# A change to a kernel

A Trainium2 kernel in raw Bass. Each change is traced through the code before it is run; then its result is given, and at the end why.

## The inputs

From the reference program:

~~~python
kernel_name = 'mk_seq_postln_d1_jaxref_r8_45a0e1'
~~~

The reference program's inputs, by name, type and shape:

~~~text
L0_attn_x: float32 [2, 1024, 128]
L0_attn_w_qkv: float32 [128, 384]
L0_attn_q_scale: float32 [8]
L0_attn_k_scale: float32 [8]
L0_attn_w_proj: float32 [128, 128]
L0_attn_b_proj: float32 [128]
L0_ffn_w1_w: float32 [512, 128]
L0_ffn_w1_s: float32 [512]
L0_ffn_w2_w: float32 [512, 128]
L0_ffn_w2_s: float32 [512]
L0_ffn_h1_w: float32 [512, 512]
L0_ffn_h1_s: float32 [512]
L0_ffn_h2_w: float32 [512, 512]
L0_ffn_h2_s: float32 [512]
L0_ffn_w3_w: float32 [128, 512]
L0_ffn_w3_s: float32 [128]
~~~

## The kernel

This version passes the check below. Parts that the changes do not touch are left out, as marked.

~~~python
from contextlib import ExitStack
import numpy as np
import concourse.bass as bass
from concourse import mybir
F32 = mybir.dt.float32
F32R = mybir.dt.float32r
BF16 = mybir.dt.bfloat16
I32 = mybir.dt.int32
ALU = mybir.AluOpType
ACT = mybir.ActivationFunctionType
AX = mybir.AxisListType
P = 128
BATCH, SEQ, DIM = 2, 1024, 128
HEADS, HD = 16, 8
TOK = BATCH * SEQ
HID = 512
CH = 512
NCH = TOK // CH
TILES = CH // P
HG = 4
NG = HEADS // HG
KT = SEQ // P
# ... lines 23 to 39 stand in the diff
    eng.wait_ge(sem, count)
def build(nc, x_t, x_n, w_qkv, cols, scale_rows, bias, w_proj, w1, w2, h1, h2, w3, cosines, sines, means, eye, out):
    ctx = ExitStack()
    with ctx:
        def sb(name, shape, dt):
            return ctx.enter_context(nc.sbuf_tensor(name, shape, dt))
        def sem(name):
            return ctx.enter_context(nc.semaphore(name))
        q_scr = nc.dram_tensor("q_scr", [HEADS, 5 * HD, TOK], BF16).ap()
        k_scr = nc.dram_tensor("k_scr", [HEADS, 3 * HD, TOK], BF16).ap()
        m_scr = nc.dram_tensor("m_scr", [PARTS, HEADS, TOK], BF16).ap()
        xT = sb("xT", [P, TOK], F32)
        xb = sb("xb", [P, NCH * TILES, P], F32)
        wq = sb("wq", [P, 5 * P], F32)
        col = sb("col", [P, NCOL], F32)
        rope = sb("rope", [P, 4 * CH], F32)
        cosT, sinT = rope[:, 0:SEQ], rope[:, SEQ:2 * SEQ]
        attnT, yT = rope[:, 0:CH], rope[:, CH:2 * CH]
        x1, yo = (rope[:, i * CH:(i + 1) * CH].rearrange("p (t c) -> p t c", t=TILES) for i in (2, 3))
        mean8 = sb("mean8", [P, P], F32)
        ident = sb("ident", [P, P], F32)
        bias_b = sb("bias_b", [P, P], F32)
        wp = sb("wp", [P, P], F32)
        srow = sb("srow", [1, 2 * HD], F32)
        flags = sb("flags", [1, 4], F32)
        flags_i = sb("flags_i", [1, 2], I32)
# ... lines 66 to 71 stand in the diff
        va = sb("va", [P, 2, KT, HG, VW], F32)
        v_all = sb("v_all", [P, BATCH, NG, KT, HG, VW], F32)
        probs = sb("probs", [P, 4, HG, CH], F32)
        parts = sb("parts", [P, 2, PARTS, 2 * CH], BF16)
        oT = sb("oT", [P, 2, CH], F32)
        rden = sb("rden", [P, TILES, HG], F32)
        attn = sb("attn", [P, TILES, P], F32)
        r1 = sb("r1", [P, TILES, P], F32)
        stats = sb("stats", [P, TILES, 6], F32)
# ... lines 81 to 84 left out
        W1, W2, H1, H2, W3 = 0, HID, 2 * HID, 2 * HID + HM * HID, 2 * HID + 2 * HM * HID
        ffn = sb("ffn", [P, 3 * HM * CH], F32)
        w_raw = ffn[:, 0:NW]
        pre_a = ffn[:, 0:HM * CH]
        pre_b = ffn[:, HM * CH:2 * HM * CH]
        act_o = ffn[:, 2 * HM * CH:3 * HM * CH]
        w_hi = sb("w_hi", [P, NW], F32R)
        w_lo = sb("w_lo", [P, NW], F32R)
        x_hi = sb("x_hi", [P, CH], F32R)
        x_lo = sb("x_lo", [P, CH], F32R)
        g_hi = sb("g_hi", [P, HM, CH], F32R)
        g_lo = sb("g_lo", [P, HM, CH], F32R)
        prep = probs[:].rearrange("p a h q -> p (a h q)")
        W2K = 2 * CH
        sq, lnv, rinv, rot_a, rot_b, hn, res = (prep[:, i * W2K:(i + 1) * W2K] for i in range(7))
        MT = HG * KT
        a_flat = attn[:].rearrange("p t c -> p (t c)")
        neg_max, max_res, max_parts = a_flat[:, 0:MT], a_flat[:, MT:2 * MT], a_flat[:, 2 * MT:5 * MT]
# ... lines 103 to 109 stand in the diff
        in_small = sem("in_small")
        in_res = sem("in_res")
        in_ffn = sem("in_ffn")
        zeros_set = sem("zeros_set")
# ... lines 114 to 119 stand in the diff
        sq_done = sem("sq_done")
        var_ready = sem("var_ready")
        ln_done = sem("ln_done")
        rinv_done = sem("rinv_done")
        rot_done = sem("rot_done")
        h_done = sem("h_done")
        p1_done = sem("p1_done")
        res_done = sem("res_done")
        p2_done = sem("p2_done")
        p3_done = sem("p3_done")
        v_evac = sem("v_evac")
        scr_out = [sem("scr_out0"), sem("scr_out1")]
        aug_in = [sem("aug_in0"), sem("aug_in1")]
        qk_ready = sem("qk_ready")
        exp_done = sem("exp_done")
        pv_done = sem("pv_done")
        o_copied = sem("o_copied")
        mix_ready = sem("mix_ready")
        mix_free = sem("mix_free")
# ... lines 139 to 141 left out
        x1_ready = sem("x1_ready")
        xs_ready = sem("x_split_ready")
        pre_ready = sem("pre_ready")
        act_done = sem("act_done")
        g_ready = sem("g_split_ready")
        yT_ready = sem("yT_ready")
        y_ready = sem("y_ready")
        stored = sem("stored")
        yo_free = sem("yo_free")
        w_split = sem("w_split")
# ... lines 152 to 157 stand in the diff
        max_taken = sem("max_taken")
        max_split = sem("max_split")
        max_turned = sem("max_turned")
        max_rows = sem("max_rows")
        max_stored = sem("max_stored")
# ... lines 163 to 169 stand in the diff
            for t in range(2):
                sp.dma_start(xT[:, t * CH:(t + 1) * CH], x_t[:, t * CH:(t + 1) * CH]).then_inc(in_x[t], 16)
            sp.dma_start(col[:], cols).then_inc(in_small, 16)
            sp.dma_start(mean8[:], means).then_inc(in_small, 16)
# ... lines 174 to 176 left out
            for t in range(2, NCH):
                sp.dma_start(xT[:, t * CH:(t + 1) * CH], x_t[:, t * CH:(t + 1) * CH]).then_inc(in_x[t], 16)
            sp.dma_start(ident[:], eye).then_inc(in_res, 16)
# ... lines 180 to 193 left out
            def load_group(c, g, first=False):
# ... lines 195 to 203 left out
                sp.dma_start(qa[MROW:MROW + PARTS, slot],
                             m_scr[:, HG * g:HG * g + HG, bass.ds(c * CH, CH)]).then_inc(aug_in[slot], 16)
                vw = KT * HG * VW
                sp.dma_start(va[:, slot].rearrange("p k h v -> p (k h v)"),
                             v_all[:].rearrange("p b g k h v -> p (b g k h v)")[:, bass.ds(b * NG * vw + g * vw, vw)]).then_inc(aug_in[slot], 16)
            def load_for_max(n, b, g):
                sp.wait_ge(max_split, n + 1)
                for s in range(PARTS):
                    sp.dma_start(ka[24 * s:24 * s + 24, 0],
                                 k_scr[bass.ds(HG * g, HG), 0:24, bass.ds(b * SEQ, SEQ)].rearrange("h r t -> r h t")).then_inc(max_in, 16)
                    for i in range(2):
                        sp.dma_start(qa[24 * s:24 * s + 24, i],
                                     q_scr[bass.ds(HG * g, HG), HD * s:HD * s + 24, bass.ds(b * SEQ + i * CH, CH)].rearrange("h r t -> r h t")).then_inc(max_in, 16)
# ... lines 217 to 223 stand in the diff
            with sp.If(wide == 1):
                store_parts(2)
                store_parts(3)
                sp.wait_ge(scr_out[0], 256)
                sp.wait_ge(scr_out[1], 256)
                with sp.Fori(0, BATCH) as b:
                    with sp.Fori(0, NG) as g:
                        n = NG * b + g
# ... lines 232 to 245 left out
            for src, at in ((w1, W1), (w2, W2), (w3, W3)):
# ... lines 247 to 249 left out
                else:
                    sp.dma_start(w_raw[:, at:at + HID], src).then_inc(in_ffn, 16)
            for src, at in ((h1, H1), (h2, H2)):
                sp.dma_start(w_raw[:, at:at + HM * HID].rearrange("p (k o) -> p k o", k=HM),
                             src.rearrange("(k p) o -> p k o", p=P)).then_inc(in_ffn, 16)
            load_group(0, 2)
            load_group(0, 3)
            sp.wait_ge(v_evac, 4)
            sp.wait_ge(scr_out[0], 256)
            sp.wait_ge(scr_out[1], 256)
            with sp.Fori(1, NCH) as c:
                for g in range(NG):
# ... lines 262 to 271 stand in the diff
                pool.wait_ge(var1, n + 1)
                pool.tensor_tensor(rs[:], ve[:], mhalf[:], ALU.pow).then_inc(rstd, 1)
            def finish(c):
                rsqrt(2 * c)
                rsqrt(2 * c + 1)
                pool.wait_ge(y_ready, c + 1)
                pool.dma_start(out.rearrange("(t p) c -> p t c", p=P)[:, bass.ds(c * TILES, TILES), :], yo).then_inc(stored, 16)
                pool.wait_ge(stored, 16 * (c + 1))
                pool.nop().then_inc(yo_free, 1)
            pool.nop().then_inc(yo_free, 1)
# ... lines 282 to 284 left out
        def _(pe):
            def prepare(t):
# ... lines 287 to 293 left out
                for i in range(TILES):
                    mm = pe.matmul(ps[:, 6 + t % 2, i * P:(i + 1) * P], xT[:, t * CH + i * P:t * CH + (i + 1) * P],
                                   wq[:, 4 * P:5 * P], start=True, stop=True)
                mm.then_inc(v_proj, 1)
                pe.wait_ge(sq_done, t + 1)
                wait(pe, ln_done, t)
                for i in range(2):
                    mm = pe.matmul(ps[:, 4 + i, :], mean8[:], sq[:, i * CH:(i + 1) * CH], start=True, stop=True)
                mm.then_inc(var_ready, 1)
            def logits(c, step, pair):
                g, kt = divmod(step, KT)
                slot = g % 2
# ... lines 306 to 312 stand in the diff
                mm.then_inc(qk_ready, 1)
            def values(c, step):
# ... lines 315 to 331 stand in the diff
                for i in range(TILES):
# ... lines 333 to 346 stand in the diff
            def x_transpose(base, c):
                bank = mix(base)
                pe.wait_ge(x1_ready, c + 1)
                for i in range(TILES):
                    mm = pe.transpose(bank[:, i * P:(i + 1) * P], x1[:, i, :], ident[:])
                mm.then_inc(mix_ready, 1)
            def split_products(bank, terms, passes):
                todo = [(w, x) for w_hl, x_hl in terms for w in w_hl[:1 + (passes > 2)] for x in x_hl]
                for i, (w, x) in enumerate(todo):
                    mm = pe.matmul(bank, w, x, start=(i == 0), stop=(i == len(todo) - 1))
# ... lines 357 to 375 stand in the diff
                pe.wait_ge(yT_ready, c + 1)
# ... lines 377 to 425 stand in the diff
                prepare(t)
# ... lines 427 to 440 stand in the diff
                    mm.then_inc(max_logits, 1)
                pe.wait_ge(max_split, n + 2)
                pe.transpose(ps[0:PARTS * MT, MIX_BANK, 0:P], max_parts, ident[:]).then_inc(max_turned, 1)
            pe.wait_ge(bound_flag, 1)
            wide = pe.value_load(flags_i[0:1, 0:1], min_val=0, max_val=1)
            with pe.If(wide == 1):
                with pe.Fori(0, BATCH * NG) as n:
                    row_maxima(n)
                pe.wait_ge(max_rows, BATCH * NG)
            chunk(0, 0)
            bank = mix(0)
            pe.wait_ge(w_split, 1)
            pe.matmul(bank[0:1, 0:1], ve[:, 0:1], ones_c[:], start=True, stop=True).then_inc(mix_ready, 1)
            pe.wait_ge(lo_flag, 1)
            low = pe.value_load(flags_i[0:1, 1:2], min_val=0, max_val=1)
            with pe.If(low == 0):
                later_chunks(2)
            with pe.If(low == 1):
# ... lines 459 to 481 stand in the diff
                    u = 2 * step + pair
                    act.wait_ge(qk_ready, 64 * c + u + 1)
# ... lines 484 to 501 stand in the diff
            def link(ins, base):
# ... lines 503 to 512 stand in the diff
            link(ins, 0)
            link(nc.vector.tensor_scalar(flags[:, 2:3], flags[:, 0:1], flags[:, 1:2], HD ** 0.5, ALU.mult, ALU.mult), 0)
            link(nc.vector.tensor_scalar(flags[:, 3:4], flags[:, 2:3], LOGIT_BOUND, None, ALU.is_gt), 0)
# ... lines 516 to 574 stand in the diff
                nc.vector.memset(ve[:], 0.0)
                for i in range(TILES):
                    ins = nc.vector.bn_aggr(mv[:, i, :], stats[:, i, :])
                link(ins, cb)
                nc.vector.tensor_scalar(ve[:], mv[:, :, 1], EPS_LN, None, ALU.add).then_inc(var1, 1)
            def scale_rows_of(n, src, dst):
                dve.wait_ge(rstd, n)
                for i in range(TILES):
                    ins = nc.vector.tensor_scalar(dst[:, i, :], src[:, i, :], mv[:, i, 0:1], rs[:, i:i + 1],
                                                  ALU.subtract, ALU.mult)
                return ins
# ... lines 586 to 663 stand in the diff
            def row_maxima(n):
                for u in range(MT):
                    dve.wait_ge(max_logits, MT * n + u + 1)
                    ins = nc.vector.tensor_reduce(neg_max[:, u:u + 1], s_tile(u).rearrange("p a q -> p (a q)"), AX.X, ALU.max, negate=True)
                    ins.then_inc(max_taken, 1)
                dve.wait_ge(max_taken, MT * (n + 1))
                src = neg_max
                for i in range(PARTS):
                    max_link(nc.vector.tensor_copy(part16, src), n, 2 * i + 1)
# ... lines 673 to 675 left out
                    else:
                        nc.vector.tensor_copy(max_parts[:, i * MT:(i + 1) * MT], part16).then_inc(max_split, 1)
                    src = max_res
                dve.wait_ge(max_turned, n + 1)
                nc.vector.tensor_copy(max_row, ps[0:PARTS * MT, MIX_BANK, 0:P]).then_inc(max_rows, 1)
                dve.wait_ge(max_stored, 16 * PARTS * (n + 1))
            wide = dve.value_load(flags_i[0:1, 0:1], min_val=0, max_val=1)
            with dve.If(wide == 1):
                dve.nop().then_inc(max_split, 1)
                with dve.Fori(0, BATCH * NG) as n:
                    row_maxima(n)
            dve.wait_ge(in_ffn, 80)
# ... lines 688 to 708 stand in the diff
    a = {k.split("_", 1)[1]: np.ascontiguousarray(v) for k, v in inputs.items()}
    x = a["attn_x"].reshape(TOK, DIM)
    swap = (np.arange(DIM) // HD) * HD + (np.arange(DIM) + HD // 2) % HD
    w = a["attn_w_qkv"]
    w_q, w_k, w_v = w[:, :DIM], w[:, DIM:2 * DIM], w[:, 2 * DIM:]
    d_of = np.arange(DIM) % HD
    q_s, k_s = a["attn_q_scale"][d_of], a["attn_k_scale"][d_of]
    by_tile = lambda s: s.reshape(HM, P).T
    half = HD // 2
# ... lines 718 to 724 left out
        "cols": np.concatenate([by_tile(a["ffn_w1_s"]), by_tile(a["ffn_w2_s"]), by_tile(a["ffn_h1_s"]), by_tile(a["ffn_h2_s"]),
                                a["ffn_w3_s"][:, None], q_s[:, None], q_s[swap][:, None], k_s[:, None], k_s[swap][:, None]], axis=1),
# ... lines 727 to 743 left out
~~~

## The check

Each version is built for the chip and then run in the instruction-level simulator with its race detector on. The run must end, and the outputs must be finite and agree with the reference within bounds. A version can fail by a data race, a semaphore race, a deadlock, NaN or inf, wrong values, a read of memory that it has not written, or a refusal by the build. The simulator fills memory that was never written with NaN and refuses most reads of bytes that still belong to an earlier tile.

## Change 1, to the kernel above

~~~diff
--- before.py
+++ after.py
@@ -23,17 +23,25 @@
 STEPS = NG * KT
 PARTS = 3
 MROW = PARTS * PARTS * HD
-KROWS = 96
+KROWS = P
 HM = HID // P
 VW = HD + 1
 EPS_RMS, EPS_LN = 1e-6, 1e-5
 LOGIT_BOUND = 60.0
 MIX_FIRST = 4
-MIX_CHUNK = 26
-CHAIN_CHUNK = 13
+MIX_CHUNK = 25
+CHAIN_CHUNK = 23
 C_S1, C_S2, C_H1, C_H2, C_W3 = 0, 4, 8, 12, 16
 C_Q, C_QS, C_K, C_KS = 17, 18, 19, 20
 NCOL = 21
+WARM = 20
+SLOTS = 2 * STEPS
+UP_SLOTS = (14, 15, 16, 17, 18, 20, 21, 22)
+GATE_STEPS = (8, 9, 11, 12)
+GATE_SLOTS = (18, 20, 23, 25)
+HIDDEN_SLOTS = ((28, 30, 32, 34), (40, 42, 44, 46))
+GELU_STEPS = (17, 23)
+O_SLOTS = (19, 35, 51)
 def wait(eng, sem, count):
     if isinstance(count, int) and count <= 0:
         return
@@ -66,6 +74,7 @@
         eps_c = sb("eps_c", [P, 1], F32)
         ones_c = sb("ones_c", [P, 1], F32)
         mhalf = sb("mhalf", [P, TILES], F32)
+        warm = sb("warm", [P, CH], BF16)
         zero16 = sb("zero16", [PARTS * HEADS, CH], BF16)
         ka = sb("ka", [KROWS, 2, HG, SEQ], BF16)
         qa = sb("qa", [KROWS, 2, HG, CH], BF16)
@@ -103,7 +112,7 @@
         max_row = oT[0:PARTS * MT, 0, 0:P // 2].bitcast(BF16)
         part16 = oT[:, 1, 0:MT // 2].bitcast(BF16)
         ps = ctx.enter_context(nc.psum_tensor("ps", [P, 8, CH], F32))
-        S_BANK, O_BANK, MIX_BANK = 0, 4, 6
+        O_BANK, MIX_BANK = 6, 7
         in_w = sem("in_w")
         in_x = [sem(f"in_x{t}") for t in range(NCH)]
         in_rope = sem("in_rope")
@@ -114,6 +123,9 @@
         consts = sem("consts")
         v_ones = sem("v_ones")
         rows_set = sem("rows_set")
+        half_set = sem("half_set")
+        o_rows_set = sem("o_rows_set")
+        warm_set = sem("warm_set")
         shift_zero = sem("shift_zero")
         qk_proj = sem("qk_proj")
         v_proj = sem("v_proj")
@@ -152,6 +164,10 @@
         lo_flag = sem("lo_flag")
         res_add = sem("res_add")
         chain = sem("chain")
+        last_up = sem("last_up")
+        last_hidden = sem("last_hidden")
+        last_act = sem("last_act")
+        last_split = sem("last_split")
         bound_flag = sem("bound_flag")
         max_in = sem("max_in")
         max_logits = sem("max_logits")
@@ -163,7 +179,7 @@
         max_chain = sem("max_chain")
         block = ctx.enter_context(nc.Block())
         def s_tile(u):
-            return ps[:, S_BANK + 2 * (u % 2):S_BANK + 2 * (u % 2) + 2, :]
+            return ps[:, 2 * (u % 3):2 * (u % 3) + 2, :]
         @block.sync
         def _(sp):
             sp.dma_start(wq[:], w_qkv).then_inc(in_w, 16)
@@ -217,7 +233,7 @@
             store_parts(0)
             store_parts(1)
             sp.wait_ge(v_ones, 1)
-            sp.wait_ge(rows_set, 1)
+            sp.wait_ge(rows_set, 2)
             sp.wait_ge(shift_zero, 16 * NCH)
             sp.wait_ge(bound_flag, 1)
             wide = sp.value_load(flags_i[0:1, 0:1], min_val=0, max_val=1)
@@ -262,10 +278,19 @@
                     load_group(c, g)
         @block.gpsimd
         def _(pool):
-            pool.memset(zero16[:], 0.0).then_inc(zeros_set, 1)
-            pool.memset(mhalf[:], -0.5)
-            pool.memset(va[:], 1.0)
             pool.memset(v_all[:], 1.0).then_inc(v_ones, 1)
+            pool.memset(zero16[:].bitcast(F32), 0.0).then_inc(zeros_set, 1)
+            pool.memset(mhalf[:], -0.5).then_inc(half_set, 1)
+            two_ones = float(np.array([0x3F803F80], np.uint32).view(np.float32)[0])
+            pool.wait_ge(v_ones, 1)
+            pool.wait_ge(zeros_set, 1)
+            pool.wait_ge(half_set, 1)
+            pool.memset(ka[64:P].rearrange("p s h t -> p (s h t)").bitcast(F32), two_ones).then_inc(rows_set, 1)
+            pool.memset(qa[64:P].rearrange("p s h t -> p (s h t)").bitcast(F32), 0.0).then_inc(rows_set, 1)
+            pool.wait_ge(rows_set, 2)
+            for t in range(NCH):
+                pool.wait_ge(p2_done, t + 1)
+                pool.tensor_tensor(parts[:, t % 2, 2, :], res, parts[:, t % 2, 1, :], ALU.subtract).then_inc(p3_done, 1)
             pool.wait_ge(in_res, 64)
             pool.tensor_tensor(xb[:], xb[:], bias_b[:, None, :].to_broadcast([P, NCH * TILES, P]), ALU.add).then_inc(res_add, 1)
             def rsqrt(n):
@@ -306,7 +331,7 @@
                 if kt == 0 and pair == 0:
                     pe.wait_ge(aug_in[slot], 128 * (2 * c + g // 2 + 1))
                 u = 2 * step + pair
-                wait(pe, exp_done, 64 * c + u - 1)
+                wait(pe, exp_done, 64 * c + (u - 2 if u >= 3 else (0, -2, -1)[u]) if u >= 3 or not isinstance(c, int) else 0)
                 for i in range(2):
                     h = 2 * pair + i
                     mm = pe.matmul(s_tile(u)[:, i, :], ka[:, slot, h, kt * P:(kt + 1) * P], qa[:, slot, h, :], start=True, stop=True)
@@ -315,17 +340,17 @@
                 g, kt = divmod(step, KT)
                 pe.wait_ge(exp_done, 64 * c + 2 * step + 2)
                 if kt == 0:
-                    wait(pe, o_copied, 4 * c + g - 1)
+                    wait(pe, o_copied, 4 * c + g)
                 for h in range(HG):
-                    mm = pe.matmul(ps[32 * h:32 * h + VW, O_BANK + g % 2, :], va[:, g % 2, kt, h, :], probs[:, step % 4, h, :],
+                    mm = pe.matmul(ps[32 * h:32 * h + VW, O_BANK, :], va[:, g % 2, kt, h, :], probs[:, step % 4, h, :],
                                    start=(kt == 0), stop=(kt == KT - 1))
                 mm.then_inc(pv_done, 1)
             use = [0, 0]
             def mix(base):
                 n = use[1]
                 use[1] += 1
-                wait(pe, mix_free, base + n - 1)
-                return ps[:, MIX_BANK + (n + use[0]) % 2, :]
+                wait(pe, mix_free, base + n)
+                return ps[:, MIX_BANK, :]
             def o_transpose(base, c, g):
                 bank = mix(base)
                 pe.wait_ge(o_copied, 4 * c + g + 1)
@@ -333,14 +358,12 @@
                     mm = pe.transpose(bank[:, i * P:(i + 1) * P], oT[:, g % 2, i * P:(i + 1) * P], ident[:])
                 mm.then_inc(mix_ready, 1)
             def project(base, c, stage):
-                if stage < 2:
-                    bank = mix(base)
+                bank = mix(base)
+                if stage == 0:
                     pe.wait_ge(attn_ready, 4 * c + 4)
-                    for i in range(2):
-                        mm = pe.transpose(bank[:, i * P:(i + 1) * P], attn[:, 2 * stage + i, :], ident[:])
+                    for i in range(TILES):
+                        mm = pe.transpose(bank[:, i * P:(i + 1) * P], attn[:, i, :], ident[:])
                 else:
-                    pe.wait_ge(mix_free, base + use[1])
-                    bank = mix(base)
                     for i in range(TILES):
                         mm = pe.matmul(bank[:, i * P:(i + 1) * P], attnT[:, i * P:(i + 1) * P], wp[:], start=True, stop=True)
                 mm.then_inc(mix_ready, 1)
@@ -357,19 +380,19 @@
                 mm.then_inc(mix_ready, 1)
             def w_at(col0):
                 return w_hi[:, col0:col0 + P], w_lo[:, col0:col0 + P]
-            def up(base, c, m, passes):
-                for w in (W1, W2):
-                    bank = mix(base)
-                    pe.wait_ge(xs_ready, c + 1)
-                    split_products(bank, [(w_at(w + m * P), (x_hi[:], x_lo[:]))], passes)
+            def up(base, c, i, passes):
+                m, w = i // 2, (W1, W2)[i % 2]
+                bank = mix(base)
+                pe.wait_ge(xs_ready, c + 1)
+                split_products(bank, [(w_at(w + m * P), (x_hi[:], x_lo[:]))], passes)
             def hidden(base, c, layer, m, passes):
                 bank = mix(base)
-                pe.wait_ge(g_ready, 3 * c + 1 + layer)
+                pe.wait_ge(g_ready, 6 * c + HM + layer)
                 w = (H1, H2)[layer]
                 split_products(bank, [(w_at(w + k * HID + m * P), (g_hi[:, k, :], g_lo[:, k, :])) for k in range(HM)], passes)
             def down(base, c, passes):
                 bank = mix(base)
-                pe.wait_ge(g_ready, 3 * c + 3)
+                pe.wait_ge(g_ready, 6 * c + HM + 2)
                 split_products(bank, [(w_at(W3 + k * P), (g_hi[:, k, :], g_lo[:, k, :])) for k in range(HM)], passes)
             def y_transpose(base, c):
                 bank = mix(base)
@@ -377,49 +400,81 @@
                 for i in range(TILES):
                     mm = pe.transpose(bank[:, i * P:(i + 1) * P], yT[:, i * P:(i + 1) * P], ident[:])
                 mm.then_inc(mix_ready, 1)
-            def ffn_at(base, c, step, passes):
-                if step == 1:
+            def ffn_at(base, c, slot, passes):
+                if slot == 3:
                     o_transpose(base, c, NG - 1)
-                if step == 2:
+                if slot == 5:
                     project(base, c, 0)
+                if slot == 7:
                     project(base, c, 1)
-                if step == 3:
-                    project(base, c, 2)
-                if step == 6:
+                if slot == 12:
                     x_transpose(base, c)
-                if 8 <= step < 12:
-                    up(base, c, step - 8, passes)
-                if 16 <= step < 20:
-                    hidden(base, c, 0, step - 16, passes)
-                if 23 <= step < 27:
-                    hidden(base, c, 1, step - 23, passes)
-                if step == 30:
+                if slot in UP_SLOTS:
+                    up(base, c, UP_SLOTS.index(slot), passes)
+                for layer in range(2):
+                    if slot in HIDDEN_SLOTS[layer]:
+                        hidden(base, c, layer, HIDDEN_SLOTS[layer].index(slot), passes)
+                if slot == 53:
                     down(base, c, passes)
-                if step == 31:
+                if slot == 57:
                     y_transpose(base, c)
             def chunk(c, passes):
                 base = 0 if passes == 0 else MIX_CHUNK * (c - 1) + MIX_FIRST
-                use[0], use[1] = (0, 0) if passes == 0 else (MIX_FIRST, 0)
+                use[1] = 0
                 for step in range(STEPS):
                     logits(c, step, 0)
+                    if passes:
+                        ffn_at(base, c - 1, 2 * step, passes)
                     logits(c, step, 1)
                     if step:
                         values(c, step - 1)
                     elif passes:
                         values(c - 1, STEPS - 1)
                     if passes:
-                        ffn_at(base, c - 1, step, passes)
-                    if step in (KT + 1, 2 * KT + 1, 3 * KT + 1):
-                        o_transpose(base, c, step // KT - 1)
+                        ffn_at(base, c - 1, 2 * step + 1, passes)
+                    if 2 * step + 1 in O_SLOTS:
+                        o_transpose(base, c, O_SLOTS.index(2 * step + 1))
+            def last_layer(done, bank0, w, rows, cols, passes, inputs):
+                for k in range(rows):
+                    inputs(k)
+                    for m in range(cols):
+                        terms = [(a, x) for a in w_at(w + (k * HID if cols > 1 else k * P) + m * P)[:1 + (passes > 2)]
+                                 for x in (g_hi[:, k, :], g_lo[:, k, :])]
+                        for i, (a, x) in enumerate(terms):
+                            mm = pe.matmul(ps[:, bank0 + m, :], a, x, start=(k == 0 and i == 0),
+                                           stop=(k == rows - 1 and i == len(terms) - 1))
+                        if k == rows - 1:
+                            mm.then_inc(done, 1)
+            def last_chunk(passes):
+                base, c = MIX_CHUNK * (NCH - 1) + MIX_FIRST, NCH - 1
+                use[1] = 0
+                values(c, STEPS - 1)
+                o_transpose(base, c, NG - 1)
+                project(base, c, 0)
+                project(base, c, 1)
+                x_transpose(base, c)
+                pe.wait_ge(xs_ready, c + 1)
+                for m in range(HM):
+                    for i, w in enumerate((W1, W2)):
+                        terms = [(a, x) for a in w_at(w + m * P)[:1 + (passes > 2)] for x in (x_hi[:], x_lo[:])]
+                        for j, (a, x) in enumerate(terms):
+                            mm = pe.matmul(ps[:, 2 * m + i, :], a, x, start=(j == 0), stop=(j == len(terms) - 1))
+                    mm.then_inc(last_up, 1)
+                last_layer(last_hidden, 0, H1, HM, HM, passes, lambda k: pe.wait_ge(last_split, max(k, 1) + 1))
+                last_layer(last_hidden, HM, H2, HM, HM, passes, lambda k: pe.wait_ge(last_split, HM + k + 1))
+                last_layer(mix_ready, MIX_BANK - 7, W3, HM, 1, passes, lambda k: pe.wait_ge(last_split, 2 * HM + k + 1))
+                pe.wait_ge(yT_ready, c + 1)
+                for i in range(TILES):
+                    mm = pe.transpose(ps[:, MIX_BANK, i * P:(i + 1) * P], yT[:, i * P:(i + 1) * P], ident[:])
+                mm.then_inc(mix_ready, 1)
             def later_chunks(passes):
                 with pe.Fori(1, NCH) as c:
                     chunk(c, passes)
                     assert use[1] == MIX_CHUNK
-                base = MIX_CHUNK * (NCH - 1) + MIX_FIRST
-                use[0], use[1] = MIX_FIRST, 0
-                values(NCH - 1, STEPS - 1)
-                for step in range(STEPS):
-                    ffn_at(base, NCH - 1, step, passes)
+                last_chunk(passes)
+            pe.wait_ge(warm_set, 1)
+            for _ in range(WARM):
+                pe.matmul(ps[:, MIX_BANK, :], warm[:, 0:P], warm[:], start=True, stop=True)
             pe.wait_ge(in_w, 16)
             pe.wait_ge(in_small, 48)
             for t in range(NCH):
@@ -427,14 +482,14 @@
             pe.wait_ge(rot_done, NCH)
             pe.wait_ge(ln_done, NCH)
             pe.wait_ge(v_evac, NCH)
-            pe.wait_ge(rows_set, 2)
+            pe.wait_ge(o_rows_set, 1)
             pe.wait_ge(in_res, 64)
             def row_maxima(n):
                 pe.wait_ge(max_in, 144 * (n + 1))
                 for u in range(MT):
                     h, t = divmod(u, KT)
-                    if u >= 2:
-                        pe.wait_ge(max_taken, MT * n + u - 1)
+                    if u >= 3:
+                        pe.wait_ge(max_taken, MT * n + u - 2)
                     for i in range(2):
                         mm = pe.matmul(s_tile(u)[:, i, :], qa[:, t // TILES, h, (t % TILES) * P:(t % TILES + 1) * P],
                                        ka[:, 0, h, i * CH:(i + 1) * CH], start=True, stop=True)
@@ -459,23 +514,42 @@
                 later_chunks(4)
         @block.scalar
         def _(act):
+            act.preload_act_table_set("natural_log_exp_and_others")
             act.wait_ge(consts, 1)
+            def part(i, t):
+                if i == 0:
+                    act.wait_ge(h_done, t + 1)
+                    if t >= 2:
+                        act.wait_ge(scr_out[t % 2], 128)
+                    nc.scalar.copy(parts[:, t % 2, 0, :], hn).then_inc(p1_done, 1)
+                else:
+                    act.wait_ge(res_done, t + 1)
+                    nc.scalar.copy(parts[:, t % 2, 1, :], res).then_inc(p2_done, 1)
             for t in range(NCH):
                 act.wait_ge(qk_proj, t + 1)
                 wait(act, var_ready, t)
                 nc.scalar.activation(sq, ps[:, 0:2, :].rearrange("p a q -> p (a q)"), ACT.Square).then_inc(sq_done, 1)
+                if t:
+                    part(0, t - 1)
                 act.wait_ge(var_ready, t + 1)
                 wait(act, rinv_done, t)
                 nc.scalar.activation(lnv, ps[:, 4:6, :].rearrange("p a q -> p (a q)"), ACT.Ln, bias=eps_c[:]).then_inc(ln_done, 1)
                 act.wait_ge(ln_done, t + 1)
                 wait(act, h_done, t)
                 nc.scalar.activation(rinv, lnv, ACT.Exp, scale=-0.5).then_inc(rinv_done, 1)
-                act.wait_ge(h_done, t + 1)
-                if t >= 2:
-                    act.wait_ge(scr_out[t % 2], 128)
-                nc.scalar.copy(parts[:, t % 2, 0, :], hn).then_inc(p1_done, 1)
-                act.wait_ge(res_done, t + 1)
-                nc.scalar.copy(parts[:, t % 2, 1, :], res).then_inc(p2_done, 1)
+                if t:
+                    part(1, t - 1)
+                act.wait_ge(v_proj, t + 1)
+                if t == 0:
+                    act.wait_ge(v_ones, 1)
+                for i in range(TILES):
+                    kt = (t % 2) * TILES + i
+                    ins = nc.scalar.copy(v_all[:, t // 2, :, kt, :, 0:HD],
+                                         ps[:, 6 + t % 2, i * P:(i + 1) * P].rearrange("p (g h d) -> p g h d", g=NG, h=HG))
+                ins.then_inc(v_evac, 1)
+            part(0, NCH - 1)
+            part(1, NCH - 1)
+            act.preload_act_table_set("exp_and_others")
             act.wait_ge(p3_done, NCH)
             def exps(c, step):
                 for pair in range(2):
@@ -484,18 +558,32 @@
                     if pair == 0:
                         wait(act, pv_done, 32 * c + step - 3)
                     nc.scalar.activation(probs[:, step % 4, 2 * pair:2 * pair + 2, :], s_tile(u), ACT.Exp).then_inc(exp_done, 1)
-            def activate(c, layer):
-                act.wait_ge(pre_ready, 3 * c + layer + 1)
-                nc.scalar.activation(act_o, pre_a, (ACT.Silu, ACT.Gelu, ACT.Gelu)[layer]).then_inc(act_done, 1)
+            def gate(c, m):
+                act.wait_ge(pre_ready, 6 * c + m + 1)
+                nc.scalar.activation(act_o[:, m * CH:(m + 1) * CH], pre_a[:, m * CH:(m + 1) * CH], ACT.Tanh, scale=0.5).then_inc(act_done, 1)
+            def gelu(c, layer):
+                act.wait_ge(pre_ready, 6 * c + HM + layer + 1)
+                nc.scalar.activation(act_o, pre_a, ACT.Gelu).then_inc(act_done, 1)
             for step in range(STEPS):
                 exps(0, step)
             with act.Fori(1, NCH) as c:
                 for step in range(STEPS):
                     exps(c, step)
-                    if step in (12, 20, 27):
-                        activate(c - 1, (12, 20, 27).index(step))
-            for layer in range(3):
-                activate(NCH - 1, layer)
+                    if step in GATE_STEPS:
+                        gate(c - 1, GATE_STEPS.index(step))
+                    if step in GELU_STEPS:
+                        gelu(c - 1, GELU_STEPS.index(step))
+            act.preload_act_table(ACT.Silu)
+            for m in range(HM):
+                act.wait_ge(last_up, m + 1)
+                nc.scalar.activation(act_o[:, m * CH:(m + 1) * CH], ps[:, 2 * m, :], ACT.Silu, scale=col[:, C_S1 + m:C_S1 + m + 1]).then_inc(last_act, 1)
+            act.preload_act_table(ACT.Gelu)
+            for layer in range(2):
+                for m in range(HM):
+                    act.wait_ge(last_hidden, HM * layer + m + 1)
+                    act.wait_ge(last_split, HM * layer + m + 1)
+                    nc.scalar.activation(act_o[:, m * CH:(m + 1) * CH], ps[:, HM * layer + m, :], ACT.Gelu,
+                                         scale=col[:, (C_H1, C_H2)[layer] + m:(C_H1, C_H2)[layer] + m + 1]).then_inc(last_act, 1)
         @block.vector
         def _(dve):
             links = [0]
@@ -503,10 +591,9 @@
                 links[0] += 1
                 ins.then_inc(chain, 1)
                 dve.wait_ge(chain, base + links[0])
+            nc.vector.memset(warm[:], 0.0).then_inc(warm_set, 1)
             nc.vector.memset(eps_c[:], EPS_RMS)
             nc.vector.memset(ones_c[:], 1.0).then_inc(consts, 1)
-            nc.vector.memset(ka[64:96], 1.0)
-            nc.vector.memset(qa[64:96], 0.0).then_inc(rows_set, 1)
             dve.wait_ge(in_small, 48)
             for i in range(2):
                 ins = nc.vector.tensor_reduce(flags[:, i:i + 1], srow[:, i * HD:(i + 1) * HD], AX.X, ALU.max, apply_absolute_value=True)
@@ -516,59 +603,52 @@
             nc.vector.tensor_copy(flags_i[:, 0:1], flags[:, 3:4]).then_inc(bound_flag, 1)
             link(nc.vector.tensor_scalar(col[:, C_Q:C_QS + 1], col[:, C_Q:C_QS + 1], HD ** -0.5, None, ALU.mult), 0)
             dve.wait_ge(in_rope, 32)
+            def residue(t):
+                dve.wait_ge(p1_done, t + 1)
+                dve.wait_ge(h_done, t + 1)
+                wait(dve, p3_done, t)
+                nc.vector.tensor_tensor(res, hn, parts[:, t % 2, 0, :], ALU.subtract).then_inc(res_done, 1)
             for t in range(NCH):
                 half = (t % 2) * CH
                 dve.wait_ge(qk_proj, t + 1)
                 for i, c_, table, dst in ((2, C_QS, sinT, rot_b), (3, C_KS, sinT, rot_b), (0, C_Q, cosT, rot_a), (1, C_K, cosT, rot_a)):
                     if i == 0:
                         dve.wait_ge(sq_done, t + 1)
+                        wait(dve, h_done, t)
                     ins = nc.vector.scalar_tensor_tensor(
                         out=dst[:, (i % 2) * CH:(i % 2 + 1) * CH], in0=ps[:, i, :], scalar=col[:, c_:c_ + 1],
                         in1=table[:, half:half + CH], op0=ALU.mult, op1=ALU.mult)
                 ins.then_inc(rot_done, 1)
                 dve.wait_ge(rot_done, t + 1)
                 link(nc.vector.tensor_tensor(rot_a, rot_a, rot_b, ALU.add), 0)
+                if t:
+                    residue(t - 1)
+                    dve.wait_ge(res_done, t)
                 dve.wait_ge(rinv_done, t + 1)
-                wait(dve, p1_done, t)
                 nc.vector.tensor_tensor(hn, rot_a, rinv, ALU.mult).then_inc(h_done, 1)
-                dve.wait_ge(v_proj, t + 1)
-                if t == 0:
-                    dve.wait_ge(v_ones, 1)
-                for i in range(TILES):
-                    kt = (t % 2) * TILES + i
-                    ins = nc.vector.tensor_copy(v_all[:, t // 2, :, kt, :, 0:HD],
-                                                ps[:, 6 + t % 2, i * P:(i + 1) * P].rearrange("p (g h d) -> p g h d", g=NG, h=HG))
-                ins.then_inc(v_evac, 1)
-                dve.wait_ge(p1_done, t + 1)
-                dve.wait_ge(h_done, t + 1)
-                wait(dve, p3_done, t)
-                nc.vector.tensor_tensor(res, hn, parts[:, t % 2, 0, :], ALU.subtract).then_inc(res_done, 1)
-                dve.wait_ge(p2_done, t + 1)
-                nc.vector.tensor_tensor(parts[:, t % 2, 2, :], res, parts[:, t % 2, 1, :], ALU.subtract).then_inc(p3_done, 1)
-            dve.wait_ge(bound_flag, 1)
-            dve.wait_ge(ln_done, NCH)
-            nc.vector.memset(ps[:, O_BANK:O_BANK + 2, :], 0.0).then_inc(rows_set, 1)
+            residue(NCH - 1)
+            dve.wait_ge(v_evac, NCH)
+            nc.vector.memset(ps[:, O_BANK, :], 0.0).then_inc(o_rows_set, 1)
             use = [0]
             def mixed(base):
                 n = use[0]
                 use[0] += 1
                 dve.wait_ge(mix_ready, base + n + 1)
                 return n
-            def bank_of(n, first):
-                return ps[:, MIX_BANK + (n + first) % 2, :]
+            mix_bank = ps[:, MIX_BANK, :]
             def copy_o(c, g):
                 dve.wait_ge(pv_done, KT * (4 * c + g + 1))
-                nc.vector.tensor_copy(oT[:, g % 2, :], ps[:, O_BANK + g % 2, :]).then_inc(o_copied, 1)
-            def normalise(base, cb, c, g, first):
+                nc.vector.tensor_copy(oT[:, g % 2, :], ps[:, O_BANK, :]).then_inc(o_copied, 1)
+            def normalise(base, cb, g):
                 n = mixed(base)
-                bank = bank_of(n, first).rearrange("p (t h r) -> p t h r", t=TILES, h=HG)
+                bank = mix_bank.rearrange("p (t h r) -> p t h r", t=TILES, h=HG)
                 link(nc.vector.reciprocal(rden[:], bank[:, :, :, HD]), cb)
                 dst = attn[:, :, g * 32:(g + 1) * 32].rearrange("p t (h d) -> p t h d", h=HG)
                 nc.vector.tensor_tensor(dst, bank[:, :, :, 0:HD], rden[:, :, :, None].to_broadcast([P, TILES, HG, HD]),
                                         ALU.mult).then_inc(mix_free, 1)
                 dve.wait_ge(mix_free, base + n + 1)
                 dve.nop().then_inc(attn_ready, 1)
-            def layer_norm(cb, src, dst):
+            def layer_norm(cb, src):
                 for i in range(TILES):
                     ins = nc.vector.bn_stats(stats[:, i, :], src[:, i, :])
                 link(ins, cb)
@@ -586,78 +666,90 @@
             def split(cb, src, hi, lo):
                 link(nc.vector.tensor_copy(hi, src), cb)
                 return nc.vector.tensor_tensor(lo, src, hi.bitcast(F32), ALU.subtract)
-            def ffn_at(base, cb, c, step, first):
-                if step == 1:
-                    normalise(base, cb, c, NG - 1, first)
-                if step == 2:
-                    for i in range(2):
-                        n = mixed(base)
-                        nc.vector.tensor_copy(attnT[:, i * 2 * P:(i + 1) * 2 * P], bank_of(n, first)[:, 0:2 * P]).then_inc(mix_free, 1)
-                if step == 3:
-                    n = mixed(base)
-                    r = r1[:].rearrange("p t c -> p (t c)")
-                    xr = xb[:].rearrange("p t c -> p (t c)")[:, bass.ds(c * CH, CH)]
-                    nc.vector.tensor_tensor(r, bank_of(n, first), xr, ALU.add).then_inc(mix_free, 1)
+            def residual(base, cb, c, tail=False):
+                n = mixed(base)
+                xr = xb[:].rearrange("p t c -> p (t c)")[:, bass.ds(c * CH, CH)]
+                nc.vector.tensor_tensor(r1[:].rearrange("p t c -> p (t c)"), mix_bank, xr, ALU.add).then_inc(mix_free, 1)
+                dve.wait_ge(mix_free, base + n + 1)
+                layer_norm(cb, r1)
+                scale_rows_of(2 * c + 1, r1, x1).then_inc(x1_ready, 1)
+            def split_x(base, cb):
+                n = mixed(base)
+                split(cb, mix_bank, x_hi[:], x_lo[:]).then_inc(mix_free, 1)
+                dve.wait_ge(mix_free, base + n + 1)
+                dve.nop().then_inc(xs_ready, 1)
+            def copy_attention(base):
+                mixed(base)
+                nc.vector.tensor_copy(attnT, mix_bank).then_inc(mix_free, 1)
+            def pre_activation(base, dst, m, c0, signal):
+                n = mixed(base)
+                nc.vector.tensor_scalar(dst[:, m * CH:(m + 1) * CH], mix_bank, col[:, c0 + m:c0 + m + 1], None, ALU.mult).then_inc(mix_free, 1)
+                if signal:
                     dve.wait_ge(mix_free, base + n + 1)
-                    layer_norm(cb, r1, x1)
-                    scale_rows_of(2 * c + 1, r1, x1).then_inc(x1_ready, 1)
-                if step == 6:
-                    n = mixed(base)
-                    split(cb, bank_of(n, first), x_hi[:], x_lo[:]).then_inc(mix_free, 1)
-                    dve.wait_ge(mix_free, base + n + 1)
-                    dve.nop().then_inc(xs_ready, 1)
-                if 8 <= step < 12:
-                    m = step - 8
-                    for c0, dst in ((C_S1, pre_a), (C_S2, pre_b)):
-                        n = mixed(base)
-                        ins = nc.vector.tensor_scalar(dst[:, m * CH:(m + 1) * CH], bank_of(n, first), col[:, c0 + m:c0 + m + 1],
-                                                      None, ALU.mult)
-                        ins.then_inc(mix_free, 1)
-                    if m == HM - 1:
-                        dve.wait_ge(mix_free, base + n + 1)
-                        dve.nop().then_inc(pre_ready, 1)
-                for layer, s0 in ((0, 16), (1, 23)):
-                    if s0 <= step < s0 + HM:
-                        m = step - s0
-                        n = mixed(base)
-                        nc.vector.tensor_scalar(pre_a[:, m * CH:(m + 1) * CH], bank_of(n, first),
-                                                col[:, (C_H1, C_H2)[layer] + m:(C_H1, C_H2)[layer] + m + 1],
-                                                None, ALU.mult).then_inc(mix_free, 1)
-                        if m == HM - 1:
-                            dve.wait_ge(mix_free, base + n + 1)
-                            dve.nop().then_inc(pre_ready, 1)
-                gh, gl = g_hi[:].rearrange("p k q -> p (k q)"), g_lo[:].rearrange("p k q -> p (k q)")
-                if step == 12:
-                    dve.wait_ge(act_done, 3 * c + 1)
-                    link(nc.vector.tensor_tensor(act_o, act_o, pre_b, ALU.mult), cb)
-                    split(cb, act_o, gh, gl).then_inc(g_ready, 1)
-                if step in (20, 27):
-                    dve.wait_ge(act_done, 3 * c + 2 + (step == 27))
-                    split(cb, act_o, gh, gl).then_inc(g_ready, 1)
-                if step == 30:
-                    n = mixed(base)
-                    nc.vector.tensor_scalar(yT, bank_of(n, first), col[:, C_W3:C_W3 + 1], None, ALU.mult).then_inc(mix_free, 1)
-                    dve.wait_ge(mix_free, base + n + 1)
-                    dve.nop().then_inc(yT_ready, 1)
-                if step == 31:
-                    n = mixed(base)
-                    nc.vector.tensor_tensor(r1[:].rearrange("p t c -> p (t c)"), bank_of(n, first),
-                                            x1.rearrange("p t c -> p (t c)"), ALU.add).then_inc(mix_free, 1)
-                    dve.wait_ge(mix_free, base + n + 1)
-                    layer_norm(cb, r1, yo)
-                    dve.wait_ge(yo_free, c + 1)
-                    scale_rows_of(2 * c + 2, r1, yo).then_inc(y_ready, 1)
-            def chunk(c, base, cb, first, with_ffn):
+                    dve.nop().then_inc(pre_ready, 1)
+            def split_tile(cb, m):
+                cols_m = act_o[:, m * CH:(m + 1) * CH]
+                return split(cb, cols_m, g_hi[:, m, :], g_lo[:, m, :])
+            def gate(cb, c, m):
+                a, u1, u2 = (v[:, m * CH:(m + 1) * CH] for v in (act_o, pre_a, pre_b))
+                dve.wait_ge(act_done, 6 * c + m + 1)
+                link(nc.vector.scalar_tensor_tensor(out=a, in0=a, scalar=1.0, in1=u1, op0=ALU.add, op1=ALU.mult), cb)
+                link(nc.vector.scalar_tensor_tensor(out=a, in0=a, scalar=0.5, in1=u2, op0=ALU.mult, op1=ALU.mult), cb)
+                split_tile(cb, m).then_inc(g_ready, 1)
+            def gelu_split(cb, c, layer):
+                dve.wait_ge(act_done, 6 * c + HM + layer + 1)
+                flat = lambda v: v[:].rearrange("p k q -> p (k q)")
+                split(cb, act_o, flat(g_hi), flat(g_lo)).then_inc(g_ready, 1)
+            def scale_y(base, c, bank):
+                n = mixed(base)
+                nc.vector.tensor_scalar(yT, bank, col[:, C_W3:C_W3 + 1], None, ALU.mult).then_inc(mix_free, 1)
+                dve.wait_ge(mix_free, base + n + 1)
+                dve.nop().then_inc(yT_ready, 1)
+            def finish(base, cb, c):
+                n = mixed(base)
+                nc.vector.tensor_tensor(r1[:].rearrange("p t c -> p (t c)"), mix_bank,
+                                        x1.rearrange("p t c -> p (t c)"), ALU.add).then_inc(mix_free, 1)
+                dve.wait_ge(mix_free, base + n + 1)
+                layer_norm(cb, r1)
+                dve.wait_ge(yo_free, c + 1)
+                scale_rows_of(2 * c + 2, r1, yo).then_inc(y_ready, 1)
+            def ffn_at(base, cb, c, slot):
+                if slot == 3:
+                    normalise(base, cb, NG - 1)
+                if slot == 5:
+                    copy_attention(base)
+                if slot == 7:
+                    residual(base, cb, c)
+                if slot == 12:
+                    split_x(base, cb)
+                if slot in UP_SLOTS:
+                    i = UP_SLOTS.index(slot)
+                    pre_activation(base, (pre_a, pre_b)[i % 2], i // 2, (C_S1, C_S2)[i % 2], i % 2 == 1)
+                if slot in GATE_SLOTS:
+                    gate(cb, c, GATE_SLOTS.index(slot))
+                for layer in range(2):
+                    if slot in HIDDEN_SLOTS[layer]:
+                        m = HIDDEN_SLOTS[layer].index(slot)
+                        pre_activation(base, pre_a, m, (C_H1, C_H2)[layer], m == HM - 1)
+                    if slot == 2 * GELU_STEPS[layer] + 2:
+                        gelu_split(cb, c, layer)
+                if slot == 53:
+                    scale_y(base, c, mix_bank)
+                if slot == 57:
+                    finish(base, cb, c)
+            def chunk(c, base, cb, with_ffn):
                 for step in range(STEPS):
                     g, kt = divmod(step, KT)
+                    if with_ffn:
+                        ffn_at(base, cb, c - 1, 2 * step)
                     if kt == 0 and g:
                         copy_o(c, g - 1)
                     if kt == 0 and g == 0 and with_ffn:
                         copy_o(c - 1, NG - 1)
                     if with_ffn:
-                        ffn_at(base, cb, c - 1, step, first)
-                    if kt == 1 and g:
-                        normalise(base, cb, c, g - 1, first)
+                        ffn_at(base, cb, c - 1, 2 * step + 1)
+                    if 2 * step + 1 in O_SLOTS:
+                        normalise(base, cb, O_SLOTS.index(2 * step + 1))
             def max_link(ins, n, k):
                 ins.then_inc(max_chain, 1)
                 dve.wait_ge(max_chain, 5 * n + k)
@@ -688,21 +780,36 @@
             link(nc.vector.tensor_copy(w_hi[:], w_raw), 0)
             link(nc.vector.tensor_tensor(w_lo[:], w_raw, w_hi[:].bitcast(F32), ALU.subtract), 0)
             nc.vector.tensor_reduce(ve[:, 0:1], w_lo[:].bitcast(F32), AX.X, ALU.max, apply_absolute_value=True).then_inc(w_split, 1)
-            chunk(0, 0, 0, 0, False)
+            chunk(0, 0, 0, False)
             n = mixed(0)
-            link(nc.vector.tensor_scalar(flags[:, 0:1], bank_of(n, 0)[0:1, 0:1], 0.0, None, ALU.not_equal), 0)
+            link(nc.vector.tensor_scalar(flags[:, 0:1], mix_bank[0:1, 0:1], 0.0, None, ALU.not_equal), 0)
             nc.vector.tensor_copy(flags_i[:, 1:2], flags[:, 0:1]).then_inc(lo_flag, 1)
             dve.nop().then_inc(mix_free, 1)
             dve.wait_ge(res_add, 1)
             start = links[0]
             with dve.Fori(1, NCH) as c:
                 use[0], links[0] = 0, 0
-                chunk(c, MIX_CHUNK * (c - 1) + MIX_FIRST, CHAIN_CHUNK * (c - 1) + start, MIX_FIRST, True)
-                assert use[0] == MIX_CHUNK and links[0] == CHAIN_CHUNK
+                chunk(c, MIX_CHUNK * (c - 1) + MIX_FIRST, CHAIN_CHUNK * (c - 1) + start, True)
+                assert use[0] == MIX_CHUNK and links[0] == CHAIN_CHUNK, links[0]
             use[0], links[0] = 0, 0
-            copy_o(NCH - 1, NG - 1)
-            for step in range(STEPS):
-                ffn_at(MIX_CHUNK * (NCH - 1) + MIX_FIRST, CHAIN_CHUNK * (NCH - 1) + start, NCH - 1, step, MIX_FIRST)
+            c, base, cb = NCH - 1, MIX_CHUNK * (NCH - 1) + MIX_FIRST, CHAIN_CHUNK * (NCH - 1) + start
+            copy_o(c, NG - 1)
+            normalise(base, cb, NG - 1)
+            copy_attention(base)
+            residual(base, cb, c)
+            split_x(base, cb)
+            for m in range(HM):
+                a = act_o[:, m * CH:(m + 1) * CH]
+                dve.wait_ge(last_act, m + 1)
+                link(nc.vector.scalar_tensor_tensor(out=a, in0=ps[:, 2 * m + 1, :], scalar=col[:, C_S2 + m:C_S2 + m + 1],
+                                                    in1=a, op0=ALU.mult, op1=ALU.mult), cb)
+                split_tile(cb, m).then_inc(last_split, 1)
+            for layer in range(2):
+                for m in range(HM):
+                    dve.wait_ge(last_act, HM * (layer + 1) + m + 1)
+                    split_tile(cb, m).then_inc(last_split, 1)
+            scale_y(base, c, ps[:, 0, :])
+            finish(base, cb, c)
 def kernel(**inputs):
     import concourse.bacc as bacc
     from concourse.bass_utils import run_bass_kernel_spmd
~~~

### Trace

1. Hunks in order.
- Constants: KROWS 96→128, MIX_CHUNK 25, CHAIN_CHUNK 23, slot tables.
- New tensor `warm`; O_BANK=6, MIX_BANK=7, both single; `s_tile` rotates over `u % 3`, banks 0–5.
- New semaphores half_set, o_rows_set, warm_set, last_up, last_hidden, last_act, last_split.
- SP waits `rows_set` 2.
- Pool now does the ka/qa memsets and the third part (`p3_done`); `memset(va)` is gone.
- PE: new exp_done, o_copied and mix_free counts; slotted FFN; separate `last_chunk`; warm-up matmuls.
- ACT: V evacuation, delayed `part`, tanh gate, last-chunk Silu/Gelu from PSUM.
- DVE: `residue`, waits removed, per-tile gate, last chunk.

2. Space. No growth from KROWS, since all 128 partitions are reserved anyway. In bytes: xT, xb, wq, col, rope 27220; four 128-column tensors 2048; small ones 112; zero16, ka, qa 25600; warm 1024; va, v_all 11520; probs 32768; parts 12288; oT 4096; rden, attn, r1, stats 4256; ffn 24576; w_hi, w_lo 45056 (NW=5632, from W3 plus four blocks); x pair 4096; g pair 16384. That is 211044, plus four unprinted lines whose used names (mv, ve, rs) are tens of bytes. The Trainium skill's SBUF page gives about 208 KiB usable, 212992. It fits, with padding.

3. ka/qa rows 64–127. Does a matmul over 128 rows read unwritten bytes? `ka[64:P]` gets 0x3F803F80 words, two bf16 ones; `qa[64:P]` gets zero. Rows 0–71 come by DMA, and in qa rows 72–74 too. The chain is Pool → rows_set 2 → SP → DMA → aug_in → PE. Rows 75–127 contribute 1×0. va without its memset: each load writes all `KT * HG * VW` columns of the slot. Closed.

4. Prologue, t=0,1,3. ACT at t=1 does sq(1), then part(0,0) on h_done 1, Ln, Exp, then part(1,0) on res_done 1. DVE at t=1 needs sq_done 2, then residue(0) needs p1_done 1, then hn(1) after `dve.wait_ge(res_done, t)`. hn(1) thus overwrites hn(0) only after both readers. rot_a is guarded by the added h_done wait, and rot_b by the linked add. res(t) waits p3_done t, which follows Pool's read and ACT's p2 read. At t=3 part(0,2) needs scr_out[0] 128, from store_parts(0), which needs only the p3 of earlier chunks; Pool has those. No cycle. v_evac(1) precedes part(0,1) on ACT, so anything relying on p3_done 2 still has it behind it. Exps on probs wait p3_done 4.

5. Removed DVE waits. `bound_flag` before DVE's value_load: could flags_i be read early? The tensor_copy is followed on DVE by the linked col scaling, whose chain increment is waited; ACT/DVE queues are strict FIFO per the Trainium skill's TensorE page, and later res_done waits follow too. `ln_done` protected banks 4–5; the memset now touches bank 6, last read by ACT's evacuation, and `dve.wait_ge(v_evac, NCH)` stands. PE waits ln_done before using banks 4–5 for logits.

6. Logit rotation. 64 % 3 = 1, so the boundary matters. u=0 uses pair 0, last used by u=63: count needed 64c, given 64c+0. u=1: last u=61, needs 64c-2, given. u=2: last u=62, needs 64c-1, given. u=3: needs 64c+1, given u-2=1. u=63 needs exp of u=60, 61, given. For c=0 the first three are skipped. row_maxima: u=3 waits 32n+1; u<3 of the next n is behind max_in, which follows max_split and all max_taken. Exact.

7. O bank. values(c,8g) waits o_copied 4c+g. DVE copies group g-1 at step 8g; PE issues values(8g-1) at step 8g and values(8g) one step later. For c=1, g=0: values(0,31) at step 0, DVE copy at step 0, values(1,0) waits 4. No cycle.

8. Mix bank. Uses per chunk: 4 (slots 3,5,7,12) + 8 + 4 + 4 + 2 + 3 O_SLOTS = 25. First chunk: 3 plus the flag = 4. PE puts even slots before values, DVE before copy_o; odd slots and then normalise agree. Does the single bank plus ACT form a ring? Gate 0 on DVE slot 18 needs tanh after exps(8), needing logits(8,1), which PE issues before slot 18; pre_ready 1 came at slot 15. Gates 1, 2, 3 at slots 20, 23, 25 need exps 9, 11, 12 and pre_ready from slots 17, 20, 22. Gelu 0: pre_ready from slot 34, ACT after exps(17), DVE at slot 36; Gelu 1: slots 46, step 23, slot 48. All forward only.

9. Counts. pre_ready, act_done, g_ready: 4+2=6 each. hidden waits 6c+4+layer; down 6c+6. Links: normalise 4, two layer norms 4, split_x 1, gates 4×3=12, gelus 2: total 23, matching the assert. pre_a is rewritten at slot 28 after gate 3, and at 40 after act_done of Gelu 0. g_hi is rewritten at slot 36 after slot 34's mix_ready. The gate value is 0.5·(tanh(u1/2)+1)·u1·u2, which is silu(u1)·u2.

10. Last chunk. Before writing banks 0–7: values(3,31) waits exp_done 256; o_transpose waits o_copied 16; xs_ready 4 follows the mix read. Up writes banks 2m and 2m+1; ACT reads 2m, DVE reads 2m+1 after last_act. H1 writes banks 0–3: k=0 waits last_split 2, so tiles 0 and 1 (banks 0–3) are drained. k=3 waits 4. H2 writes banks 4–7 after last_split 5, past all four gates. W3 writes bank 0 after last_split 9; bank 0's Gelu was read long before.

11. Is g_hi[:, m] overwritten while H1 still reads it? last_hidden 1 fires in row k=3, when k=0 reads are in-order done; tile 3 is rewritten only after last_hidden 4, the last matmul. act_o[m] rewritten by Gelu: ACT waits last_split 4·layer+m+1, DVE's read. mix_ready: n=4 by W3, n=5 by the y transpose in bank 7, read last by ACT Gelu m=3 of layer 1, which precedes yT_ready. Interleaved groups are in separate banks, so first_mm clears do not cross (the Trainium skill's PSUM page). Weight columns match the earlier `w + k * HID + m * P`.

12. Small additions. warm: memset → warm_set → PE, bank 7, then prepare on the same engine. Pool's subtraction uses SBUF only. The V copies on ACT wait v_proj and v_ones. PE's reuse of bank 6+t%2 lies in lines left out, under the same semaphore v_evac.

13. Weighing. No suspicion stayed open on printed lines. The riskiest new access is H1's write to banks 0–3 while ACT and DVE drain the up products, closed by `last_split, max(k, 1) + 1`. The remaining doubt is the table-preload calls and left-out waits. The forecast is that the version passes.

Verdict before the run: it passes the check (chance of passing: 83 in 100).

### Result

The version passed the check.

## Why change 1 passed

A near version failed with a data race:

~~~text
RaceCondition: Serialization hazard (Pool instruction with Q7 core 4 writing SBUF partitions 64-79 then Pool instruction with Q7 core 0 writing SBUF partitions 64-79): the earlier instruction is Pool instruction #5 and engine Pool is only synchronized with Pool instructions through #4 when the current instruction issues; two Q7 cores both reading, or both writing, the same 16 SBUF partitions at the same time can corrupt data and hang the Pool engine (seen on trn2 hardware). Make the Pool engine wait for the earlier instruction's completion before it issues the current one.
Earlier instruction:
[cut]
~~~

From that version to this one:

~~~diff
--- before.py
+++ after.py
@@ -124,4 +124,5 @@
         v_ones = sem("v_ones")
         rows_set = sem("rows_set")
+        half_set = sem("half_set")
         o_rows_set = sem("o_rows_set")
         warm_set = sem("warm_set")
@@ -233,5 +234,5 @@
             store_parts(1)
             sp.wait_ge(v_ones, 1)
-            sp.wait_ge(rows_set, 1)
+            sp.wait_ge(rows_set, 2)
             sp.wait_ge(shift_zero, 16 * NCH)
             sp.wait_ge(bound_flag, 1)
@@ -279,9 +280,13 @@
         def _(pool):
             pool.memset(v_all[:], 1.0).then_inc(v_ones, 1)
+            pool.memset(zero16[:].bitcast(F32), 0.0).then_inc(zeros_set, 1)
+            pool.memset(mhalf[:], -0.5).then_inc(half_set, 1)
             two_ones = float(np.array([0x3F803F80], np.uint32).view(np.float32)[0])
-            pool.memset(ka[64:P].rearrange("p s h t -> p (s h t)").bitcast(F32), two_ones)
-            pool.memset(zero16[:].bitcast(F32), 0.0).then_inc(zeros_set, 1)
+            pool.wait_ge(v_ones, 1)
+            pool.wait_ge(zeros_set, 1)
+            pool.wait_ge(half_set, 1)
+            pool.memset(ka[64:P].rearrange("p s h t -> p (s h t)").bitcast(F32), two_ones).then_inc(rows_set, 1)
             pool.memset(qa[64:P].rearrange("p s h t -> p (s h t)").bitcast(F32), 0.0).then_inc(rows_set, 1)
-            pool.memset(mhalf[:], -0.5)
+            pool.wait_ge(rows_set, 2)
             for t in range(NCH):
                 pool.wait_ge(p2_done, t + 1)
@@ -610,4 +615,5 @@
                     if i == 0:
                         dve.wait_ge(sq_done, t + 1)
+                        wait(dve, h_done, t)
                     ins = nc.vector.scalar_tensor_tensor(
                         out=dst[:, (i % 2) * CH:(i % 2 + 1) * CH], in0=ps[:, i, :], scalar=col[:, c_:c_ + 1],
~~~

The easiest place to break is the new group of Pool memsets. `v_all[:]` starts at partition 0, so Q7 core 4 writes partitions 64-79. `ka[64:P]` starts at 64, so core 0 writes those same partitions. The version holds because `pool.wait_ge(v_ones, 1)` stands before the `ka` memset, with the waits on `zeros_set` and `half_set` beside it. `mhalf` also spans all 128 partitions, which is why it gets `half_set`. `pool.wait_ge(rows_set, 2)` then separates the `ka` and `qa` memsets from the 128-partition subtraction.

The near version issued the `ka` memset right after the `v_all` memset with no wait. The message names core 4, then core 0, on partitions 64-79. The part shown does not name the tiles, but the near version's order fixes the earlier one: before its memsets that start at 64, only `v_all` reaches partitions 64-79 from partition 0, and `ka` is the first of those memsets after it. In the near version only `qa` raised `rows_set`; now both memsets do, so SP's wait becomes 2.

The deciding rule comes from the message: two Q7 cores must not both write the same 16 partitions unless Pool has waited for the earlier instruction. The Trainium skill's GPSIMD page supports it: consecutive Pool instructions are no barrier between cores. Harm from the near version on a chip: not run here.

The trace in hindsight. The forecast was right, but no step closed the Pool hazard. Step 3 follows "Pool → rows_set 2 → SP" for written bytes only, and step 12 says "Pool's subtraction uses SBUF only"; neither weighs which Q7 core writes which partitions. Step 13 put the greatest risk at H1's banks, which `last_split` does order.

Step 6 is false in "u=63 needs exp of u=60, 61": 63 % 3 = 0, so only u=60 matters, giving count 64c+61, which the wait supplies. The other counts hold on recount: 211044 bytes, 25 mix uses, 23 links.

Step 3's DMA rows, step 2's remaining tensors, step 4's `store_parts` and step 12's bank reuse rest partly on left-out lines. The simulator pass settles the doubts about table preloads and left-out waits for this check only.

To carry over. When memsets move to Pool, list each operand's start partition and work out which Q7 core covers which 16 partitions. Where two neighbouring Pool instructions give the same partitions to different cores, look for a wait on the earlier one's completion.
